# A change to a kernel

A Trainium2 kernel in raw Bass. Each change is traced through the code before it is run; then its result is given, and at the end why.

## The inputs

From the reference program:

~~~python
kernel_name = 'mk_cond_resid_d4_seqx_r4_a2c222'
~~~

The reference program's inputs, by name, type and shape:

~~~text
x: float32 [8, 512, 256]
cond_1024: float32 [8, 256]
L0_cond_W1: float32 [256, 256]
L0_cond_b1: float32 [256]
L0_cond_W2: float32 [256, 256]
L0_cond_b2: float32 [256]
L1_cond_router_W: float32 [512, 8]
L1_cond_router_bias: float32 [8]
L1_cond_w1: float32 [256, 512]
L1_cond_w3: float32 [256, 512]
L1_cond_w2: float32 [512, 256]
L1_cond_W1e: float32 [8, 256, 256]
L1_cond_W2e: float32 [8, 256, 256]
L2_cond_Wx: float32 [256, 1024]
L2_cond_Wh: float32 [256, 1024]
L2_cond_b: float32 [1024]
L3_cond_W: float32 [256, 512]
L3_cond_b: float32 [256]
L3_cond_alpha: float32 [256]
~~~

## The kernel

This version passes the check below. Parts that the changes do not touch are left out, as marked.

~~~python
from contextlib import ExitStack
import numpy as np
import concourse.bass as bass
from concourse import mybir
F32, F16, BF16, U32 = mybir.dt.float32, mybir.dt.float16, mybir.dt.bfloat16, mybir.dt.uint32
ALU = mybir.AluOpType
ACT = mybir.ActivationFunctionType
AX = mybir.AxisListType
B, T, D = 8, 512, 256
P = 128
KD = D // P
STEPS = 16
TOK = STEPS * B
CHUNKS = T // STEPS
PART = STEPS // 2
PTOK = PART * B
PARTS = T // PART
HS, HE, E = 512, 256, 8
HB = KD * B
SCALE = 256.0
SHARED = 2
UNITS = SHARED + E
SUMS = UNITS - 1
ROUTE = 15
LAG = PART + 2
IG_TILES, FO_TILES = (0, 1, 6, 7), (2, 3, 4, 5)
TILES = [("ig", j) for j in range(4)] + [("fo", j) for j in range(4)]
FIRST_UP = STEPS + PART - 1
def base(c):
    return STEPS * c - FIRST_UP
PIECES = {
    -14: [("router",)],
    -1: [("up", 0, 0, 0, 3)],
    0: [("up", 0, 0, 3, 6), ("up", 0, 1), ("up", 0, 2), ("up", 0, 3)],
    2: [("up", 1, 0), ("up", 1, 1), ("up", 1, 2, 0, 3)],
    3: [("up", 1, 2, 3, 6), ("up", 1, 3), ("up", 2, 0), ("up", 2, 1)],
    4: [("down", 0, 0)],
    5: [("down", 0, 1), ("up", 3, 0)],
    6: [("up", 3, 1), ("down", 1, 0), ("down", 1, 1)],
    7: [("down", 2, 0), ("down", 2, 1), ("up", 4, 0)],
    8: [("up", 4, 1), ("down", 3, 0), ("down", 3, 1)],
    9: [("up", 5, 0), ("up", 5, 1)],
    10: [("down", 4, 0), ("down", 4, 1), ("up", 6, 0)],
    11: [("up", 6, 1), ("down", 5, 0), ("down", 5, 1)],
    12: [("up", 7, 0), ("up", 7, 1), ("down", 6, 0)],
    13: [("down", 6, 1), ("up", 8, 0), ("up", 8, 1)],
    14: [("down", 7, 0), ("down", 7, 1), ("up", 9, 0, 0, 5)],
    15: [("up", 9, 0, 5, 6), ("up", 9, 1), ("down", 8, 0), ("down", 8, 1)],
    17: [("down", 9, 0), ("down", 9, 1)],
    18: [("turn",)],
    20: [("gate", 0, 0), ("gate", 0, 1), ("gate", 0, 2), ("gate", 0, 3), ("gate", 0, 4, 0, 2)],
    21: [("gate", 0, 4, 2, 7), ("gate", 0, 5), ("gate", 0, 6)],
    22: [("gate", 0, 7)],
}
for j in range(8):
    PIECES[23 + j] = [("gate", 1, j)] if j < 2 else [("gate", 1, j, 0, 5)] if j == 2 else \
        [("gate", 1, j - 1, 5, 7), ("gate", 1, j, 0, 5 if j < 7 else 7)]
ORDER = {"gate": 0, "up": 1, "down": 2, "first gate": 3, "turn": 4, "router": 5}
UP_END = {0: 0, 1: 3, 2: 4, 3: 6, 4: 8, 5: 9, 6: 11, 7: 12, 8: 13, 9: 15}
GLU_LATE_AT = (1, 4)
HID_HI_LATE_AT = (2, 5)
HID_EARLY_AT, HID_LATE_AT = {1: 5}, {0: 3}
SUM_EARLY_AT = {2: 8, 3: 9, 4: 11, 5: 12, 6: 14, 8: 16, 9: 18}
SUM_LATE_AT = {1: 7, 7: 15}
HID_LO_EARLY_AT = {0: 4, 1: 6}
HID_LO_LATE_AT = {2: 6, 3: 8, 4: 9, 5: 10, 6: 12, 7: 13, 8: 14, 9: 16}
X1_AT, X1_SPLIT_AT, LOGITS_AT, POW_AT, ROUTING_AT = -19, -15, -13, -10, -9
X2_AT, X2_LOW_AT = 19, (19, 20)
Z_AFTER, SCAN_INPUTS_AFTER, Y_AFTER = PART, LAG, LAG + PART + 3
WARM_FROM = base(CHUNKS - 1) + 15
SPARE = {15: 2, 17: 0, 19: 18, 16: 18, 20: 3, 21: 8}
BEGIN, END = base(0) + X1_AT, T - PART + Y_AFTER + 1
FIRST = BEGIN - 1
GLU_SPLIT_AT, GLU_DOWN_SPLIT_AT = (FIRST, base(0) - 12), (2, 4)
UP_SPLIT_AT = (-10, 2, 3, 4, 6, 7, 9, 10)
DOWN_SPLIT_AT = (5, 6, 8, 9, 10, 12, 13, 15)
def live(s):
    return [(c, s - base(c)) for c in range(CHUNKS) if X1_AT <= s - base(c) <= 30]
def part_at(s, after):
    p, more = divmod(s - after, PART)
    return p if more == 0 and 0 <= p < PARTS else None
def wait(eng, sem, count):
    if count > 0:
        eng.wait_ge(sem, count)
def build(nc, x, cond, vec_cols, L0_W1, L0_W2, router_W, router_b, w1, w3, w2, W1e, W2e,
          Wx, Wh, bias_rows, L3_W, out):
    with ExitStack() as ctx:
        def sb(name, shape, dt=F32):
            return ctx.enter_context(nc.sbuf_tensor(name, shape, dt))
        def pb(name, shape):
            return ctx.enter_context(nc.psum_tensor(name, shape, F32))
        def sem(name):
            return ctx.enter_context(nc.semaphore(name))
        def pair(name, shape):
            return sb(name + "_hi", shape, F16), sb(name + "_lo", shape, F16)
        ident = sb("ident", [P, P])
        expert_row = sb("expert_row", [P, E])
        euler = sb("euler", [P, E])
        NB = 5 * KD
        pick = sb("pick", [P, NB], BF16)
        pick_tok = sb("pick_tok", [P, NB, PTOK], BF16)
        gateW1 = sb("gateW1", [P, KD, D])
        gateW2 = sb("gateW2", [P, KD, D])
        vecs = sb("vecs", [P, 3, KD])
        routerW = sb("routerW", [P, 2 * KD, E])
        router_bias = sb("router_bias", [P, E])
# ... lines 107 to 116 left out
        Wx_p, Wh_p = pair("Wx", [P, KD, 4 * D]), pair("Wh", [P, KD, 4 * D])
        router_p = pair("router", [P, KD, E])
        leak_p = pair("leakW", [P, 2 * KD, D])
        keep = sb("keep", [P, KD])
# ... lines 121 to 129 left out
        cond2 = sb("cond2", [P, KD, B])
        cond_tok = sb("cond_tok", [P, KD, STEPS, B])
        pre = sb("pre", [P, 2, KD, B])
        sig = sb("sig", [P, 2, KD, B])
# ... lines 134 to 162 left out
        norm = sb("norm", [P, 1])
        even = sb("even", [P, 1])
        evened = sb("evened", [P, E])
        combine = sb("combine", [P, 2, E])
        gate_sums = sb("gate_sums", [P, 2, 4 * HB])
        cell_gates = sb("cell_gates", [P, 2, 5 * HB])
        parts = sb("parts", [P, 2, HB])
        tanh_c = sb("tanh_c", [P, HB])
        h_both = sb("h_both", [P, 2, KD, 2, B], F16)
        h2 = sb("h2", [P, 2, KD, PART, B])
        s_add = sb("s_add", [P, 2, PART, B, KD, 2])
        s_turn = sb("s_turn", [P, B, KD, 2])
        s_links = sb("s_links", [P, B, KD, 2])
        z_of = [s_add[:, r, :, :, :, 0].rearrange("p t b k -> p k (t b)") for r in range(2)]
        s_pre = s_links[:, :, :, 1].rearrange("p b k -> p k b")
        leaked = sb("leaked", [P, KD, B])
        s_both = sb("s_both", [P, 2, KD, 2, B], F16)
        s_sums = sb("s_sums", [P, KD * B])
        s_hist = sb("s_hist", [P, 2, KD, PART, B])
        y = sb("y", [P, 2, KD, PART, B])
        ig_ps = [pb(f"ig_ps{r}", [P, 2, 4, PTOK]) for r in range(2)]
        fo_ps = [pb(f"fo_ps{r}", [P, 2, 4, PTOK]) for r in range(2)]
        up_ps = [pb(f"up_ps{r}", [P, 4, TOK]) for r in range(2)]
        tok_ps = pb("tok_ps", [P, 512])
        scan_ps = pb("scan_ps", [P, 2, KD, PTOK])
        w_cond, w_gate, w_vecs, w_bias = sem("w_cond"), sem("w_gate"), sem("w_vecs"), sem("w_bias")
        w_router = sem("w_router")
        w_glu, w_glu_down = sem("w_glu"), sem("w_glu_down")
        w_up, w_down = [sem(f"w_up{n}") for n in range(4)], [sem(f"w_down{n}") for n in range(4)]
        w_x, w_h, w_leak = sem("w_x"), sem("w_h"), sem("w_leak")
        w_high, w_low = sem("w_high"), sem("w_low")
        x_here = [sem("x_here0"), sem("x_here1")]
        y_stored = [sem("y_stored0"), sem("y_stored1")]
        consts = sem("consts")
        chain = sem("chain")
        gate_ps_ready, gate_pre, gate_tanh_ready = sem("gate_ps_ready"), sem("gate_pre"), sem("gate_tanh_ready")
        gate_hid, cond_tok_ready, cond_ps_ready = sem("gate_hid"), sem("cond_tok_ready"), sem("cond_ps_ready")
        two_ready = sem("two_ready")
        pick_ready, pick_tok_ready = sem("pick_ready"), sem("pick_tok_ready")
        bias_chain = sem("bias_chain")
        x1_ready, x1_high, x1_low = sem("x1_ready"), sem("x1_high"), sem("x1_low")
        x2_ready, x2_high, x2_low = sem("x2_ready"), sem("x2_high"), sem("x2_low")
        router_done, logits_ready, exp_ready = sem("router_done"), sem("logits_ready"), sem("exp_ready")
        route = sem("route")
        up_done = sem("up_done")
        tanh_ready, glu_half, glu_done = sem("tanh_ready"), sem("glu_half"), sem("glu_done")
        gelu_done, hid_ready = sem("gelu_done"), sem("hid_ready")
        down_done, sum_done, sum_turned = sem("down_done"), sem("sum_done"), sem("sum_turned")
        inputs_done = sem("inputs_done")
        f_done, ig_done, o_done = sem("f_done"), sem("ig_done"), sem("o_done")
        f_summed, ig_summed, o_summed = sem("f_summed"), sem("ig_summed"), sem("o_summed")
        igf_act = sem("igf_act")
        parts_done, cell_done, tanh_done = sem("parts_done"), sem("cell_done"), sem("tanh_done")
        hi_ready, h2_ready, lo_ready = sem("hi_ready"), sem("h2_ready"), sem("lo_ready")
# ... lines 217 to 222 left out
        G = 3 * D
        every = slice(None)
        SPLITS = [("router", router_p, every, every, routerW[:, 0:KD], SCALE, (w_router, 16), FIRST)]
        for q in range(SHARED):
            cols, tiles = slice(2 * P * q, 2 * P * (q + 1)), slice(2 * q, 2 * (q + 1))
            SPLITS += [(f"w1_{q}", w1_p, every, cols, w1_sb, SCALE, (w_glu, 32), GLU_SPLIT_AT[q]),
                       (f"w3_{q}", w3_p, every, cols, w3_sb, SCALE, (w_glu, 32), GLU_SPLIT_AT[q]),
                       (f"w2_{q}", w2_p, tiles, every, w2_sb, SCALE, (w_glu_down, 16), base(0) + GLU_DOWN_SPLIT_AT[q])]
        for e in range(E):
            tiles = slice(KD * e, KD * (e + 1))
            SPLITS += [(f"W1e_{e}", W1e_p, tiles, every, W1e_sb, SCALE, (w_up[e // 2], 16), base(0) + UP_SPLIT_AT[e]),
                       (f"W2e_{e}", W2e_p, tiles, every, W2e_sb, SCALE, (w_down[e // 2], 16),
                        base(0) + DOWN_SPLIT_AT[e])]
        for gate in range(4):
            cols, double = slice(D * gate, D * (gate + 1)), 2 if D * gate == G else 1
            SPLITS += [(f"Wx_{gate}", Wx_p, every, cols, Wx_sb, double * SCALE, (w_x, 16), base(0) + 16 + gate),
                       (f"Wh_{gate}", Wh_p, every, cols, Wh_sb, double * SCALE / 2, (w_h, 16), base(0) + 20 + gate // 2)]
        for n in range(2):
            tiles = slice(KD * n, KD * (n + 1))
            SPLITS += [(("Ws", "Wz")[n], leak_p, tiles, every, leakW, SCALE, (w_leak, 16), 3 + 2 * n)]
        SPLITS.sort(key=lambda split: split[-1])
        def split_count(name):
            return [split[0] for split in SPLITS].index(name) + 1
        def splits_at(s):
            for n, (_, (hi, lo), mid, cols, src, factor, arrival, when) in enumerate(SPLITS):
                if when == s:
                    yield n + 1, src[:, mid, cols], hi[:, mid, cols], lo[:, mid, cols], factor, arrival
        def hid_free(eng, c, q):
            wait(eng, down_done, UNITS * c + q - 2)
        block = ctx.enter_context(nc.Block())
        @block.sync
        def _(sp):
            def load(dst, src, s):
                sp.dma_start(dst, src).then_inc(s, 16)
            def load_x(c):
                wait(sp, x1_ready, c - 1)
                sp.dma_start(x_in[:, c % 2], x[:, :, TOK * c:TOK * (c + 1)]).then_inc(x_here[c % 2], 16)
# ... lines 260 to 273 left out
            for s in range(BEGIN, END + 1):
                for c, v in live(s):
                    if v == X1_AT + 1 and c + 2 < CHUNKS:
                        load_x(c + 2)
                p = part_at(s, Y_AFTER + 1)
                if p is not None:
                    sp.wait_ge(y_ready, KD * (p + 1))
                    sp.dma_start(out[:, :, PTOK * p:PTOK * (p + 1)], y[:, p % 2].rearrange("p k t b -> p k (t b)"))\
# ... lines 282 to 285 left out
        def _(pool):
            pool.memset(ident[:, :], 0.0).then_inc(consts, 1)
            pool.wait_ge(consts, 1)
            pool.affine_select(out=ident[:, :], in_=ident[:, :], compare_op=ALU.not_equal, fill=1.0,
                               base=0, pattern=[[-1, P]], channel_multiplier=1).then_inc(consts, 1)
            pool.iota(expert_row[:, :], pattern=[[1, E]], base=0, channel_multiplier=0,
                      allow_small_or_imprecise_dtypes=True).then_inc(consts, 1)
            pool.memset(euler[:, :], float(np.e)).then_inc(consts, 1)
            pool.memset(bias_parts[:, :], 0.0).then_inc(consts, 1)
            pool.memset(cell_gates[:, 0, 3 * HB:4 * HB], 0.0).then_inc(consts, 1)
            pool.memset(s_turn[:, :, :, :], 0.0).then_inc(consts, 1)
            pool.wait_ge(chain, CH_STATE)
# ... lines 298 to 305 left out
                def link(ins):
                    links[0] += 1
                    ins.then_inc(bias_chain, 1)
                    pool.wait_ge(bias_chain, links[0])
# ... lines 310 to 322 left out
            def behind_h(s):
                if 0 <= s < T - 1:
                    pool.wait_ge(lo_ready, s + 2)
            def behind_s_lo(scan):
                if 0 <= scan < T - 1:
                    pool.wait_ge(s_lo_ready, scan + 2)
            def add_leaked(scan):
                add = s_add[:, scan // PART % 2, scan % PART].rearrange("p b k n -> p k b n")
                pool.wait_ge(z_ready, scan // PART + 1)
                pool.wait_ge(leaked_ready, scan + 1)
                pool.tensor_tensor(add[:, :, :, 1], add[:, :, :, 0], leaked[:, :, :], ALU.add).then_inc(add_ready, 1)
            for s in range(BEGIN, END + 1):
# ... lines 335 to 354 left out
                p = part_at(s, Z_AFTER)
                if p is not None:
                    pool.wait_ge(z_high, p + 1)
                    behind_h(s)
                    pool.tensor_tensor(z_p[1][:, :, :], z_of[p % 2], z_p[0][:, :, :], ALU.subtract).then_inc(z_split, 1)
                for k in range(KD):
                    p = part_at(s, Y_AFTER + k)
                    if p is not None:
                        wait(pool, y_stored[p % 2], 16 * (p // 2))
                        pool.wait_ge(s_hist_ready, PART * (p + 1))
                        behind_h(s)
                        pool.tensor_tensor(y[:, p % 2, k].rearrange("p t b -> p (t b)"), z_of[p % 2][:, k],
                                           s_hist[:, p % 2, k].rearrange("p t b -> p (t b)"), ALU.add)\
                            .then_inc(y_ready, 1)
                for c, v in live(s):
                    if v == POW_AT:
                        pool.wait_ge(logits_ready, c + 1)
# ... lines 372 to 381 left out
        def _(act):
            def load(dst, src, s):
                act.dma_start(dst, src).then_inc(s, 16)
# ... lines 385 to 389 left out
            def split_high(s):
                for _, src, hi, _, factor, arrival in splits_at(s):
                    act.wait_ge(*arrival)
                    act.activation(hi, src, ACT.Copy, scale=factor).then_inc(w_high, 1)
            act.wait_ge(consts, CONSTS)
            act.activation(table_in[:, :], cell_gates[:, 0, 3 * HB:3 * HB + 1], ACT.Gelu)
            for n in range(2):
                act.wait_ge(gate_pre, KD * (n + 1))
                act.activation(sig[:, n], pre[:, n], ACT.Tanh, scale=0.5).then_inc(gate_tanh_ready, 1)
                if n == 0:
                    split_high(FIRST)
            def gelu(s, to):
                for c, v in live(s):
                    for q in range(SHARED, UNITS):
                        if v == UP_END[q] + 1:
                            r, sums = (UNITS * c + q) % 3, up_ps[q % 2][:, 0:2, :].rearrange("p a n -> p (a n)")
                            act.wait_ge(up_done, UNITS * c + q + 1)
                            hid_free(act, c, q)
                            if to == 0:
                                act.activation(hid_p[0][:, r], sums, ACT.Gelu, scale=1.0 / SCALE)
                            else:
                                act.activation(hid[:, r], sums, ACT.Gelu, scale=1.0 / SCALE).then_inc(gelu_done, 1)
            def next_state(scan):
                if not 0 <= scan < T:
                    return
                act.wait_ge(s_pre_done, scan + 1)
                if scan < T - 1:
                    act.activation(s_both[:, (scan + 1) % 2, :, 0, :], s_pre, ACT.Tanh, scale=0.5).then_inc(s_hi_ready, 1)
                act.activation(s_hist[:, scan // PART % 2, :, scan % PART, :], s_pre, ACT.Tanh, scale=0.5)\
                   .then_inc(s_hist_ready, 1)
            for s in range(BEGIN, END + 1):
                scan = s - LAG
                gelu(s, 0)
                next_state(scan - 1)
                split_high(s)
                gelu(s, 1)
                for c, v in live(s):
                    if v == X1_SPLIT_AT:
                        act.wait_ge(x1_ready, c + 1)
                        act.activation(x1_p[0][:, c % 2], x1T[:, c % 3], ACT.Copy).then_inc(x1_high, 1)
                    for q in range(SHARED):
                        if v == UP_END[q] + 1:
                            act.wait_ge(up_done, UNITS * c + q + 1)
                            act.activation(gate_tanh[:, q, :], up_ps[q][:, 0:2, :].rearrange("p a n -> p (a n)"),
                                           ACT.Tanh, scale=0.5 / SCALE).then_inc(tanh_ready, 1)
                    if v == X2_AT:
                        wait(act, inputs_done, c)
                        for half in range(2):
                            toks = slice(PTOK * half, PTOK * (half + 1))
                            act.wait_ge(x2_ready, 2 * c + half + 1)
                            act.activation(x2_p[0][:, :, toks], x2T[:, c % 2, :, toks], ACT.Copy).then_inc(x2_high, 1)
                if 0 <= s < T:
                    now, then = cell_gates[:, s % 2], cell_gates[:, (s + 1) % 2]
                    act.wait_ge(ig_summed, s + 1)
                    act.activation(now[:, 0:3 * HB], gate_sums[:, s % 2, 0:3 * HB], ACT.Tanh, scale=0.5 / SCALE)\
                       .then_inc(igf_act, 1)
                p = part_at(s, Z_AFTER)
                if p is not None:
                    wait(act, scan_in_done, p)
                    act.wait_ge(z_ready, p + 1)
                    act.activation(z_p[0][:, :, :], z_of[p % 2], ACT.Copy).then_inc(z_high, 1)
                if 0 <= s < T:
                    act.wait_ge(o_summed, s + 1)
                    act.activation(now[:, 4 * HB:5 * HB], gate_sums[:, s % 2, 3 * HB:4 * HB], ACT.Tanh,
                                   scale=0.5 / SCALE)
                    act.wait_ge(cell_done, s + 1)
                    act.activation(tanh_c[:, :], then[:, 3 * HB:4 * HB], ACT.Tanh, scale=0.5).then_inc(tanh_done, 1)
                if 0 <= scan < T:
                    act.wait_ge(s_summed, scan + 1)
                    act.activation(s_turn[:, :, :, 1].rearrange("p b k -> p k b"),
                                   s_sums[:, :].rearrange("p (k b) -> p k b", b=B), ACT.Tanh, scale=0.5 / SCALE).then_inc(s_sig, 1)
        @block.vector
        def _(dve):
            links = [0]
            def link(ins):
                links[0] += 1
                ins.then_inc(chain, 1)
                dve.wait_ge(chain, links[0])
            def split_low(s):
                for count, src, hi, lo, factor, arrival in splits_at(s):
                    dve.wait_ge(*arrival)
                    dve.wait_ge(w_high, count)
                    dve.scalar_tensor_tensor(out=lo, in0=src, scalar=factor, in1=hi, op0=ALU.mult,
                                             op1=ALU.subtract).then_inc(w_low, 1)
# ... lines 474 to 477 left out
            for k in range(KD):
                dve.tensor_copy(cond_tok[:, k], condT[:, k].unsqueeze(1).broadcast_to([P, STEPS, B]))\
                   .then_inc(cond_tok_ready, 1)
            dve.wait_ge(w_vecs, 16 * 2)
# ... lines 482 to 490 left out
            for n in range(2):
                dve.wait_ge(gate_ps_ready, n + 1)
                for o in range(KD):
                    dve.tensor_scalar(pre[:, n, o], tok_ps[:, HB * n + B * o:HB * n + B * (o + 1)],
                                      (1.0, 0.5)[n], vecs[:, n, o:o + 1], ALU.mult, ALU.add).then_inc(gate_pre, 1)
                dve.wait_ge(gate_tanh_ready, n + 1)
                if n == 0:
# ... lines 498 to 502 left out
                    split_low(FIRST)
                else:
                    dve.tensor_scalar(two_plus_gate[:, :, :], sig[:, 1], 0.5, 2.5, ALU.mult, ALU.add)\
                       .then_inc(two_ready, 1)
            def routing(c, u):
                def after(n):
                    dve.wait_ge(route, ROUTE * c + n)
                if u == 0:
                    dve.wait_ge(exp_ready, c + 1)
                    dve.tensor_scalar(exp_plus[:, :], exp_neg[:, :], 1.0, None, ALU.add).then_inc(route, 1)
                if u == 1:
                    after(1)
                    dve.reciprocal(scores[:, :], exp_plus[:, :]).then_inc(route, 1)
                if u == 2:
                    after(2)
                    dve.tensor_tensor(biased[:, :], scores[:, :], router_bias[:, :], ALU.add).then_inc(route, 1)
                if u == 3:
                    after(3)
                    dve.tensor_copy(took_wait[:, :], biased[:, 0:1])
                    dve.max(out=best[:, :], in_=biased[:, :]).then_inc(route, 1)
                if u == 4:
                    after(4)
                    dve.tensor_copy(took_wait[:, :], best[:, 0:1])
                    dve.max_index(best_at[:, :], best[:, :], biased[:, :]).then_inc(route, 1)
                if u == 5:
                    after(5)
                    dve.tensor_copy(best_atf[:, :], best_at[:, 0:2]).then_inc(route, 1)
                if u == 6:
                    after(6)
                    dve.tensor_scalar(is_first[:, :], expert_row[:, :], best_atf[:, 0:1], None,
                                      ALU.is_equal).then_inc(route, 1)
                if u == 7:
                    after(7)
                    dve.scalar_tensor_tensor(out=chosen[:, :], in0=expert_row[:, :], scalar=best_atf[:, 1:2],
                                             in1=is_first[:, :], op0=ALU.is_equal, op1=ALU.add).then_inc(route, 1)
                if u == 8:
                    after(8)
                    dve.scalar_tensor_tensor(out=chosen_scores[:, :], in0=scores[:, :], scalar=1.0,
                                             in1=chosen[:, :], op0=ALU.mult, op1=ALU.mult,
                                             accum_out=denom[:, :]).then_inc(route, 1)
                if u == 9:
                    after(9)
                    dve.tensor_scalar(denom_eps[:, :], denom[:, :], 1e-9, None, ALU.add).then_inc(route, 1)
                if u == 10:
                    dve.tensor_scalar(even[:, :], denom[:, :], 1e-9, 0.5, ALU.is_le, ALU.mult).then_inc(route, 1)
                if u == 11:
                    after(10)
                    dve.reciprocal(recip[:, :], denom_eps[:, :]).then_inc(route, 1)
                if u == 12:
                    after(11)
                    dve.tensor_scalar(evened[:, :], chosen[:, :], even[:, 0:1], None, ALU.mult).then_inc(route, 1)
                if u == 13:
                    after(12)
                    dve.scalar_tensor_tensor(out=norm[:, :], in0=denom[:, :], scalar=1e-9, in1=recip[:, :],
                                             op0=ALU.is_gt, op1=ALU.mult).then_inc(route, 1)
                if u == 14:
                    after(14)
                    dve.scalar_tensor_tensor(out=combine[:, c % 2, :], in0=chosen_scores[:, :],
                                             scalar=norm[:, 0:1], in1=evened[:, :], op0=ALU.mult, op1=ALU.add)\
                       .then_inc(route, 1)
# ... lines 563 to 575 left out
            def glu(c, q):
                dve.wait_ge(tanh_ready, SHARED * c + q + 1)
                dve.scalar_tensor_tensor(out=glu_tmp[:, q, :], in0=gate_tanh[:, q, :], scalar=1.0,
                                         in1=up_ps[q][:, 0:2, :].rearrange("p a n -> p (a n)"),
                                         op0=ALU.add, op1=ALU.mult).then_inc(glu_half, 1)
            def glu_hid(c, q, to):
                dve.wait_ge(glu_half, SHARED * c + q + 1)
                hid_free(dve, c, q)
                return dve.scalar_tensor_tensor(out=to[:, (UNITS * c + q) % 3], in0=glu_tmp[:, q, :],
                                                scalar=0.5 / SCALE ** 2,
                                                in1=up_ps[q][:, 2:4, :].rearrange("p a n -> p (a n)"),
                                                op0=ALU.mult, op1=ALU.mult)
            def hid_low(c, q):
                r = (UNITS * c + q) % 3
                if q < SHARED:
                    dve.wait_ge(glu_done, 2 * (SHARED * c + q + 1))
                else:
                    dve.wait_ge(gelu_done, E * c + q - SHARED + 1)
                dve.tensor_tensor(hid_p[1][:, r], hid[:, r], hid_p[0][:, r], ALU.subtract).then_inc(hid_ready, 1)
            def early(s):
                split_low(s)
                p = part_at(s, Z_AFTER)
                if p is not None:
                    c, half = p // 2, p % 2
                    dve.wait_ge(h2_ready, PART * (p + 1))
                    dve.wait_ge(x2_ready, 2 * c + half + 1)
                    wait(dve, y_ready, KD * (p - 1))
                    dve.scalar_tensor_tensor(
                        out=z_of[p % 2], in0=h2[:, p % 2].rearrange("p k t b -> p k (t b)"), scalar=0.5,
                        in1=x2T[:, c % 2, :, PTOK * half:PTOK * (half + 1)], op0=ALU.mult, op1=ALU.add)\
                        .then_inc(z_ready, 1)
                for c, v in live(s):
                    if v == X2_AT:
                        dve.wait_ge(sum_turned, c + 1)
                        dve.wait_ge(router_done, min(c + 3, CHUNKS))
                        sums = tok_ps[:, D:2 * D].rearrange("p (k n) -> p k n", k=KD)
                        for half in range(2):
                            toks = slice(PTOK * half, PTOK * (half + 1))
                            dve.scalar_tensor_tensor(out=x2T[:, c % 2, :, toks], in0=sums[:, :, toks],
                                                     scalar=1.0 / (3.0 * SCALE), in1=x1T[:, c % 3, :, toks],
                                                     op0=ALU.mult, op1=ALU.add).then_inc(x2_ready, 1)
                    for q in SUM_EARLY_AT:
                        if v == SUM_EARLY_AT[q]:
                            sum_unit(c, q)
                    if v == X1_AT:
# ... lines 621 to 623 left out
                        dve.tensor_tensor(x1T[:, c % 3].rearrange("p k (t b) -> p k t b", b=B),
                                          x_in[:, c % 2].rearrange("p k (t b) -> p k t b", b=B),
                                          two_plus_gate[:, :, :].unsqueeze(2).broadcast_to([P, KD, STEPS, B]),
                                          ALU.mult).then_inc(x1_ready, 1)
                    if v == X1_SPLIT_AT and c == 0:
                        dve.wait_ge(x1_high, 1)
                        dve.tensor_tensor(x1_p[1][:, 0], x1T[:, 0], x1_p[0][:, 0], ALU.subtract).then_inc(x1_low, KD)
# ... lines 631 to 636 left out
            def late(s):
                for c, v in live(s):
                    for q in SUM_LATE_AT:
                        if v == SUM_LATE_AT[q]:
                            sum_unit(c, q)
                    for q in range(SHARED):
                        if v == HID_HI_LATE_AT[q] and (c, q) != (0, 0):
                            glu_hid(c, q, hid_p[0]).then_inc(glu_done, 1)
                        if v == GLU_LATE_AT[q]:
                            glu(c, q)
                    if c == 0 and v == GLU_LATE_AT[0]:
                        glu_hid(0, 0, hid_p[0]).then_inc(glu_done, 1)
                        glu_hid(0, 0, hid).then_inc(glu_done, 1)
                    for q in HID_LATE_AT:
                        if v == HID_LATE_AT[q] and (c, q) != (0, 0):
                            glu_hid(c, q, hid).then_inc(glu_done, 1)
                    for q in HID_LO_LATE_AT:
                        if v == HID_LO_LATE_AT[q]:
                            hid_low(c, q)
            def route_step(s):
                for c, v in live(s):
                    if v == LOGITS_AT:
                        dve.wait_ge(router_done, c + 1)
                        dve.scalar_tensor_tensor(out=neg_logits[:, :], in0=tok_ps[:, 0:E], scalar=-1.0 / SCALE,
                                                 in1=cond_logits[:, :], op0=ALU.mult, op1=ALU.subtract)\
                           .then_inc(logits_ready, 1)
                    if ROUTING_AT <= v < ROUTING_AT + ROUTE:
                        routing(c, v - ROUTING_AT)
            def summed(to, ps, tiles, s):
                at = s % PART * B
                return dve.tensor_reduce(gate_sums[:, s % 2, to].rearrange("p (j b) -> p j b", b=B),
                                         ps[:, :, tiles, at:at + B].rearrange("p a j b -> p j b a"), AX.X, ALU.add)
            for s in range(BEGIN, END + 1):
                scan = s - LAG
                early(s)
                if 0 <= s < T:
                    half = s // PART % 2
                    now, then = cell_gates[:, s % 2], cell_gates[:, (s + 1) % 2]
                    dve.wait_ge(f_done, s + 1)
                    summed(slice(2 * HB, 3 * HB), fo_ps[half], slice(0, 2), s).then_inc(f_summed, 1)
                if 0 <= scan - 1 < T - 1:
                    dve.wait_ge(s_hist_ready, scan)
                    dve.tensor_tensor(s_both[:, scan % 2, :, 1, :],
                                      s_hist[:, (scan - 1) // PART % 2, :, (scan - 1) % PART, :],
                                      s_both[:, scan % 2, :, 0, :], ALU.subtract).then_inc(s_lo_ready, 1)
                if 0 <= s < T:
                    dve.wait_ge(ig_done, s + 1)
                    summed(slice(0, 2 * HB), ig_ps[half], slice(0, 4), s).then_inc(ig_summed, 1)
                late(s)
                if 0 <= s < T:
                    pairs = now[:, 0:4 * HB].rearrange("p (a x) -> p a x", a=2)
                    dve.wait_ge(igf_act, s + 1)
                    dve.scalar_tensor_tensor(out=parts[:, :, :], in0=pairs[:, :, 0:HB], scalar=1.0,
                                             in1=pairs[:, :, HB:2 * HB], op0=ALU.add, op1=ALU.mult)\
                       .then_inc(parts_done, 1)
                    dve.wait_ge(o_done, s + 1)
                    summed(slice(3 * HB, 4 * HB), fo_ps[half], slice(2, 4), s).then_inc(o_summed, 1)
                    dve.wait_ge(parts_done, s + 1)
                    dve.scalar_tensor_tensor(out=then[:, 3 * HB:4 * HB], in0=parts[:, 1], scalar=0.5,
                                             in1=parts[:, 0], op0=ALU.mult, op1=ALU.add).then_inc(cell_done, 1)
                if 0 <= scan < T:
                    s_at = scan % PART * B
                    dve.wait_ge(s_done, scan + 1)
# ... lines 700 to 703 left out
                if 0 <= s < T:
                    o = now[:, 4 * HB:5 * HB].rearrange("p (k b) -> p k b", b=B)
                    tc = tanh_c[:, :].rearrange("p (k b) -> p k b", b=B)
                    h_now = h2[:, s // PART % 2, :, s % PART, :]
# ... lines 708 to 725 left out
        def _(pe):
# ... lines 727 to 734 left out
            for n, w, src in ((0, gateW1, condT), (1, gateW2, hid_gate)):
                if n == 1:
                    pe.wait_ge(gate_hid, 1)
                for o in range(KD):
                    for k in range(KD):
                        at = HB * n + B * o
                        ins = mm(tok_ps[:, at:at + B], w[:, k, P * o:P * (o + 1)], src[:, k, :],
                                 start=(k == 0), stop=(k == KD - 1))
                ins.then_inc(gate_ps_ready, 1)
            def add(to, w, a, start=False):
                return mm(to, w, a, start=start, stop=True, skip_group_check=True)
            def add_split(to, W, a, start=False):
                add(to, W[0], a[0], start=start)
                add(to, W[1], a[0])
                return add(to, W[0], a[1])
            def gate_tile(c, half, n, first=0, end=7):
                which, j = TILES[n]
                ps, tile = (ig_ps, IG_TILES[j]) if which == "ig" else (fo_ps, FO_TILES[j])
                toks, cols = slice(PTOK * half, PTOK * (half + 1)), slice(P * tile, P * (tile + 1))
                to = ps[half][:, 0, j, :]
                if n == 0:
                    if c == 0 and half == 0:
                        pe.wait_ge(bias_chain, BIAS_STEPS)
                        pe.wait_ge(pick_tok_ready, 1)
                        pe.wait_ge(w_low, split_count("Wx_3"))
                    pe.wait_ge(x2_low, 2 * c + half + 1)
                if first == 0:
                    add(to, bias_parts[:, :], pick_tok[:, tile], start=(j == 0))
                products = [(k, w_part, a_part) for k in range(KD) for w_part, a_part in ((0, 0), (1, 0), (0, 1))]
                for k, w_part, a_part in products[max(first - 1, 0):end - 1]:
                    ins = add(to, Wx_p[w_part][:, k, cols], x2_p[a_part][:, k, toks])
                if half == 1 and n == len(TILES) - 1 and end == 7:
                    ins.then_inc(inputs_done, 1)
            def scan_inputs(p, o):
                if o == 0:
                    if p == 0:
                        pe.wait_ge(w_low, len(SPLITS))
                    pe.wait_ge(z_split, p + 1)
                    wait(pe, s_summed, PART * p)
                add(scan_ps[:, 0, o, :], bias_parts[:, :], pick_tok[:, 4 * KD + o], start=(o == 0))
                for k in range(KD):
                    ins = add_split(scan_ps[:, 0, o, :], [w[:, KD + k, P * o:P * (o + 1)] for w in leak_p],
                                    [a[:, k] for a in z_p])
                if o == KD - 1:
                    ins.then_inc(scan_in_done, 1)
            def up(c, q, part, first=0, end=6):
                ps = up_ps[q % 2]
                if part == 0 and first == 0:
                    if q == 0:
                        pe.wait_ge(x1_low, KD * (c + 1))
# ... lines 785 to 787 left out
                    elif q < 2 * SHARED:
                        pe.wait_ge(glu_done, 2 * (SHARED * c + q - 1))
                    else:
                        pe.wait_ge(gelu_done, E * c + q - 3)
                if c == 0 and part % 2 == 0 and first == 0:
                    pe.wait_ge(w_low, split_count(f"w{1 if part == 0 else 3}_{q}" if q < SHARED
                                                  else f"W1e_{q - SHARED}"))
                products = [(k, w_part, a_part) for k in range(KD) for w_part, a_part in ((0, 0), (1, 0), (0, 1))]
                for n, (k, w_part, a_part) in list(enumerate(products))[first:end]:
                    if q < SHARED:
                        at = 2 * P * q + P * (part % 2)
                        W = (w1_p, w3_p)[part // 2][w_part][:, k, at:at + P]
                    else:
                        W = W1e_p[w_part][:, KD * (q - SHARED) + k, P * part:P * (part + 1)]
                    ins = add(ps[:, part, :], W, x1_p[a_part][:, c % 2, k], start=(part == 0 and n == 0))
                if part == (3 if q < SHARED else 1) and end == 6:
                    ins.then_inc(up_done, 1)
            def down(c, q, part):
                if part == 0:
                    pe.wait_ge(hid_ready, UNITS * c + q + 1)
                    if q == 0:
                        wait(pe, x2_ready, 2 * c)
                        pe.wait_ge(logits_ready, min(c + 2, CHUNKS))
                    elif q >= SHARED:
                        pe.wait_ge(sum_done, SUMS * c + q - 1)
                    if c == 0:
                        pe.wait_ge(w_low, split_count(f"w2_{q}" if q < SHARED else f"W2e_{q - SHARED}"))
                W = [w[:, 2 * q + part, :] for w in w2_p] if q < SHARED else \
                    [w[:, 2 * (q - SHARED) + part, :] for w in W2e_p]
                ins = add_split(tok_ps[:, 0:D], [h[:, (UNITS * c + q) % 3, TOK * part:TOK * (part + 1)] for h in hid_p],
                                W, start=(part == 0 and q != 1))
                if part == 1:
                    ins.then_inc(down_done, 1)
            def turn(c):
                pe.wait_ge(sum_done, SUMS * (c + 1))
                for h in range(KD):
                    ins = pe.transpose(tok_ps[:, D + P * h:D + P * (h + 1)], moe_sum[:, P * h:P * (h + 1)], ident[:, :])
                ins.then_inc(sum_turned, 1)
            def router(c):
                pe.wait_ge(x1_low, KD * (c + 1))
                if c == 0:
                    pe.wait_ge(w_low, split_count("router"))
                    pe.wait_ge(two_ready, 1)
                for h in range(KD):
                    for x_part, w_part in ((0, 0), (0, 1), (1, 0)):
                        ins = add(tok_ps[:, 0:E], x1_p[x_part][:, c % 2, h], router_p[w_part][:, h],
                                  start=(h == 0 and x_part == w_part))
                ins.then_inc(router_done, 1)
            def fill_pieces(s):
                pieces = [(ORDER["first gate" if v in (20, 25) else piece[0]], c, piece)
                          for c, v in live(s) for piece in PIECES.get(v, [])]
                return sorted(pieces, key=lambda one: one[0])
            def spare_matmuls(s):
                pe.wait_ge(gelu_done, E * CHUNKS - 1)
                v = s - base(CHUNKS - 1)
                count = SPARE.get(v, 8 if part_at(s, SCAN_INPUTS_AFTER) is not None else 15 if v <= 30 else 18)
                if s >= T:
                    count = 12
                for n in range(count):
                    add(up_ps[0][:, n % 4, :], W1e_p[0][:, n % KD, P * (n % 2):P * (n % 2 + 1)],
                        x1_p[0][:, (CHUNKS - 1) % 2, n % KD], start=True)
            def fill(pieces):
                for _, c, piece in pieces:
                    if piece[0] == "gate":
                        gate_tile(c, *piece[1:])
                    elif piece[0] == "up":
                        up(c, *piece[1:])
                    elif piece[0] == "down":
                        down(c, *piece[1:])
                    elif piece[0] == "turn":
                        turn(c)
                    else:
                        router(c)
            for s in range(BEGIN, END + 1):
                scan = s - LAG
                if 0 <= s < T:
                    if s == 0:
                        pe.wait_ge(w_low, split_count("Wh_3"))
                    half, at, h = s // PART % 2, s % PART * B, h_both[:, s % 2]
                    def low_weights(ps, j, tile):
                        for k in range(KD):
                            add(ps[half][:, 0, j, at:at + B], Wh_p[1][:, k, P * tile:P * (tile + 1)], h[:, k, 0, :])
                    def high_weights(ps, j, tile):
                        for k in range(KD):
                            ins = add(ps[half][:, :, j, at:at + B], Wh_p[0][:, k, P * tile:P * (tile + 1)], h[:, k])
                        return ins
                    pe.wait_ge(hi_ready, s + 1)
                    for j in range(2):
                        low_weights(fo_ps, j, FO_TILES[j])
                    for j in range(4):
                        low_weights(ig_ps, j, IG_TILES[j])
                    pe.wait_ge(lo_ready, s + 1)
                    for j in range(2):
                        ins = high_weights(fo_ps, j, FO_TILES[j])
                    ins.then_inc(f_done, 1)
                    for j in range(4):
                        ins = high_weights(ig_ps, j, IG_TILES[j])
                    ins.then_inc(ig_done, 1)
                p = part_at(s, SCAN_INPUTS_AFTER)
                def scan_low():
                    pe.wait_ge(s_hi_ready, scan + 1)
                    for o in range(KD):
                        for k in range(KD):
                            add(scan_ps[:, 0, o, s_at:s_at + B], leak_p[1][:, k, P * o:P * (o + 1)],
                                s_both[:, scan % 2, k, 0, :])
                s_at = scan % PART * B
                pieces = fill_pieces(s)
                if p is not None:
                    scan_inputs(p, 0)
                elif 0 <= scan < T:
                    scan_low()
                if 0 <= s < T:
                    if p is None:
                        ahead = 2 if [piece[0] for _, _, piece in pieces[:2]] == ["gate", "gate"] else 1
                        fill(pieces[:ahead])
                        pieces = pieces[ahead:]
                    pe.wait_ge(f_summed, s + 1)
                    for j in range(2, 4):
                        low_weights(fo_ps, j, FO_TILES[j])
                    for j in range(2, 4):
                        ins = high_weights(fo_ps, j, FO_TILES[j])
                    ins.then_inc(o_done, 1)
                if p is not None:
                    scan_inputs(p, 1)
                    scan_low()
                if 0 <= scan < T:
                    pe.wait_ge(s_lo_ready, scan + 1)
                    for o in range(KD):
                        for k in range(KD):
                            ins = add(scan_ps[:, :, o, s_at:s_at + B], leak_p[0][:, k, P * o:P * (o + 1)],
                                      s_both[:, scan % 2, k])
                    ins.then_inc(s_done, 1)
                fill(pieces)
                if WARM_FROM <= s < T - 1 + LAG:
                    spare_matmuls(s)
CONSTS = 7
CH_STATE = 3
BIAS_STEPS = 10
def kernel(**inputs):
    import concourse.bacc as bacc
    from concourse.bass_utils import run_bass_kernel_spmd
    def rows(a):
        return np.ascontiguousarray(np.asarray(a))
    lstm_b, leak_b = rows(inputs["L2_cond_b"]).reshape(8, P), rows(inputs["L3_cond_b"]).reshape(KD, P)
    bias_rows = np.zeros((P, P), np.float32)
    for row in (0, 32, 64):
        bias_rows[row:row + 8], bias_rows[row + 8:row + 8 + KD] = lstm_b, leak_b
    laid = [
        ("x", rows(inputs["x"]).reshape(B, T, KD, P).transpose(3, 2, 1, 0).reshape(P, KD, T * B)),
        ("cond", rows(inputs["cond_1024"]).T),
        ("vec_cols", np.stack([rows(inputs[name]).reshape(KD, P).T
                               for name in ("L0_cond_b1", "L0_cond_b2", "L3_cond_alpha")], axis=1)),
        ("L0_W1", rows(inputs["L0_cond_W1"]).T),
        ("L0_W2", rows(inputs["L0_cond_W2"]).T),
        ("router_W", inputs["L1_cond_router_W"]),
        ("router_b", inputs["L1_cond_router_bias"]),
        ("w1", inputs["L1_cond_w1"]),
# ... lines 945 to 955 left out
    for name, a in laid:
        a = rows(a)
        arrays[name + "_dram"] = a
        args.append(nc.dram_tensor(name + "_dram", a.shape, mybir.dt.from_np(a.dtype), kind="ExternalInput").ap())
    out = nc.dram_tensor("out_dram", (P, KD, T * B), F32, kind="ExternalOutput").ap()
    build(nc, *args, out)
    got = run_bass_kernel_spmd(nc, [arrays], core_ids=[0]).results[0]["out_dram"]
    return np.ascontiguousarray(got.reshape(P, KD, T, B).transpose(3, 2, 1, 0).reshape(B, T, D))
~~~

## The check

Each version is built for the chip and then run in the instruction-level simulator with its race detector on. The run must end, and the outputs must be finite and agree with the reference within bounds. A version can fail by a data race, a semaphore race, a deadlock, NaN or inf, wrong values, a read of memory that it has not written, or a refusal by the build. The simulator fills memory that was never written with NaN and refuses most reads of bytes that still belong to an earlier tile.

## Change 1, to the kernel above

~~~diff
--- before.py
+++ after.py
@@ -55,6 +55,7 @@
 for j in range(8):
     PIECES[23 + j] = [("gate", 1, j)] if j < 2 else [("gate", 1, j, 0, 5)] if j == 2 else \
         [("gate", 1, j - 1, 5, 7), ("gate", 1, j, 0, 5 if j < 7 else 7)]
+TOK_BANK = ("down", "turn", "router")
 ORDER = {"gate": 0, "up": 1, "down": 2, "first gate": 3, "turn": 4, "router": 5}
 UP_END = {0: 0, 1: 3, 2: 4, 3: 6, 4: 8, 5: 9, 6: 11, 7: 12, 8: 13, 9: 15}
 GLU_LATE_AT = (1, 4)
@@ -79,6 +80,8 @@
 def part_at(s, after):
     p, more = divmod(s - after, PART)
     return p if more == 0 and 0 <= p < PARTS else None
+def sums_in_psum(s):
+    return (s - base(0)) % STEPS not in (4, *SUM_LATE_AT.values())
 def wait(eng, sem, count):
     if count > 0:
         eng.wait_ge(sem, count)
@@ -184,6 +187,9 @@
         fo_ps = [pb(f"fo_ps{r}", [P, 2, 4, PTOK]) for r in range(2)]
         up_ps = [pb(f"up_ps{r}", [P, 4, TOK]) for r in range(2)]
         tok_ps = pb("tok_ps", [P, 512])
+        igf_ps = tok_ps[:, D:D + 3 * HB]
+        def igf_sums(s):
+            return igf_ps if sums_in_psum(s) else gate_sums[:, s % 2, 0:3 * HB]
         scan_ps = pb("scan_ps", [P, 2, KD, PTOK])
         w_cond, w_gate, w_vecs, w_bias = sem("w_cond"), sem("w_gate"), sem("w_vecs"), sem("w_bias")
         w_router = sem("w_router")
@@ -441,7 +447,7 @@
                 if 0 <= s < T:
                     now, then = cell_gates[:, s % 2], cell_gates[:, (s + 1) % 2]
                     act.wait_ge(ig_summed, s + 1)
-                    act.activation(now[:, 0:3 * HB], gate_sums[:, s % 2, 0:3 * HB], ACT.Tanh, scale=0.5 / SCALE)\
+                    act.activation(now[:, 0:3 * HB], igf_sums(s), ACT.Tanh, scale=0.5 / SCALE)\
                        .then_inc(igf_act, 1)
                 p = part_at(s, Z_AFTER)
                 if p is not None:
@@ -664,7 +670,8 @@
                         routing(c, v - ROUTING_AT)
             def summed(to, ps, tiles, s):
                 at = s % PART * B
-                return dve.tensor_reduce(gate_sums[:, s % 2, to].rearrange("p (j b) -> p j b", b=B),
+                sums = gate_sums[:, s % 2, to] if to.stop > 3 * HB else igf_sums(s)[:, to]
+                return dve.tensor_reduce(sums.rearrange("p (j b) -> p j b", b=B),
                                          ps[:, :, tiles, at:at + B].rearrange("p a j b -> p j b a"), AX.X, ALU.add)
             for s in range(BEGIN, END + 1):
                 scan = s - LAG
@@ -672,6 +679,9 @@
                 if 0 <= s < T:
                     half = s // PART % 2
                     now, then = cell_gates[:, s % 2], cell_gates[:, (s + 1) % 2]
+                    for c, v in live(s):
+                        if v == X2_AT:
+                            dve.wait_ge(x2_ready, 2 * (c + 1))
                     dve.wait_ge(f_done, s + 1)
                     summed(slice(2 * HB, 3 * HB), fo_ps[half], slice(0, 2), s).then_inc(f_summed, 1)
                 if 0 <= scan - 1 < T - 1:
@@ -846,8 +856,10 @@
                 for n in range(count):
                     add(up_ps[0][:, n % 4, :], W1e_p[0][:, n % KD, P * (n % 2):P * (n % 2 + 1)],
                         x1_p[0][:, (CHUNKS - 1) % 2, n % KD], start=True)
-            def fill(pieces):
+            def fill(s, pieces):
                 for _, c, piece in pieces:
+                    if piece[0] in TOK_BANK and 0 <= s < T and sums_in_psum(s):
+                        pe.wait_ge(igf_act, s + 1)
                     if piece[0] == "gate":
                         gate_tile(c, *piece[1:])
                     elif piece[0] == "up":
@@ -899,7 +911,9 @@
                 if 0 <= s < T:
                     if p is None:
                         ahead = 2 if [piece[0] for _, _, piece in pieces[:2]] == ["gate", "gate"] else 1
-                        fill(pieces[:ahead])
+                        if sums_in_psum(s) and pieces and pieces[0][2][0] in TOK_BANK:
+                            ahead = 0
+                        fill(s, pieces[:ahead])
                         pieces = pieces[ahead:]
                     pe.wait_ge(f_summed, s + 1)
                     for j in range(2, 4):
@@ -917,7 +931,7 @@
                             ins = add(scan_ps[:, :, o, s_at:s_at + B], leak_p[0][:, k, P * o:P * (o + 1)],
                                       s_both[:, scan % 2, k])
                     ins.then_inc(s_done, 1)
-                fill(pieces)
+                fill(s, pieces)
                 if WARM_FROM <= s < T - 1 + LAG:
                     spare_matmuls(s)
 CONSTS = 7
~~~

### Trace

1. The diff, hunk by hunk.
- `TOK_BANK` names the pieces whose matmuls write `tok_ps`: down, turn, router.
- `sums_in_psum(s)` is false when (s+23)%16 is 4, 7 or 15, since `base(0)` = -23.
- `igf_ps` is `tok_ps[:, 256:304]`. `igf_sums(s)` picks that or the old SBUF slice `gate_sums[:, s % 2, 0:48]`.
- The ACT tanh reads `igf_sums(s)`.
- `summed` writes the f and i/g sums to `igf_sums(s)`; the o sums stay in `gate_sums`.
- DVE gains `wait_ge(x2_ready, 2 * (c + 1))` at v = 19, before the f sum.
- `fill(s, pieces)` adds `pe.wait_ge(igf_act, s + 1)` before TOK_BANK pieces. `ahead` becomes 0 if the first piece is one of them and the sums are in PSUM.
- Both `fill` calls pass s.

2. Operands. HB = 16. For f, `to` = slice(32,48) and stop 48 is not above 48, so it goes to `igf_sums(s)[:, 32:48]`, rearranged to (2,8). For i/g, `to` is slice(0,32), giving (4,8). For o, stop 64 keeps `gate_sums`. ACT reads columns 0:48, all rewritten every step. The PSUM writes are fp32 by VectorE with a single PSUM input, which is legal. `tok_ps` has 512 fp32, one bank, so columns 256..303 are in bounds. No new space is used.

3. Who else uses this bank? PE in the step loop: down (0:256), turn (256:512), router (0:8). DVE in the step loop: `sum_unit` (its body left out), the x2 reads of 256:512, and the logits read of 0:8. The Trainium skill's PSUM page says two different engines in one bank and quadrant collide even at disjoint columns, reads against reads included, so order is needed between all PE, DVE and ACT uses.

4. PE against the DVE writes of step s. Could a down of step s-1 still write when DVE stores the f sum? DVE first runs `dve.wait_ge(f_done, s + 1)`. The increment is on a matmul issued after all pieces of step s-1, and the TensorE page says matmuls start and complete in program order. At s = 0 the same wait covers the pieces of s = -1 and the prologue. That direction is ordered.

5. PE pieces of step s against the window from the f write to the ACT read. PE after `f_done` does i/g tiles, scan matmuls, up or gate pieces: other banks. A TOK_BANK piece meets `pe.wait_ge(igf_act, s + 1)`. `igf_act` is incremented once per step by the tanh that reads the sums, and that tanh waits for `ig_summed`, so the wait covers the f write, the i/g write and the read.

6. Steps without PSUM sums, residues 4, 7, 15. There a down may run with no such wait. Could the ACT read of step s-1 be in flight? PE passed `hi_ready >= s + 1`, which is for the state of step s; that state needs `tanh_c` of s-1, behind `cell_done`, itself behind DVE's `wait_ge(igf_act, s)`. The read has ended. The next PSUM sum is behind `f_done >= s + 2`. Ordered.

7. Residue of each DVE read against the ACT read. Early `sum_unit` runs before this step's sums, and DVE waited `igf_act` in the previous step. ACT starts its read only after `ig_summed`, from a later instruction of the strict FIFO queue. Late `sum_unit`, v = 7 and 15, falls between `ig_summed` and the igf wait, just where ACT could be reading; both residues are excluded, so ACT reads SBUF then. `route_step` appears nowhere between `early(s)` and the igf wait in printed lines; its call is in left-out lines after that wait. The logits read at v = -13 is therefore beyond `igf_act`. `glu` and `glu_hid` in `late` read `up_ps`, other banks.

8. Does a sum overwrite the turned output before x2 is made? Turn is at v = 18 (residue 2). Example c = 1: base -7, s = 11. `igf_act >= 12` passes, then the transposes write 256:512. At s = 12, v = 19, `early` waits `sum_turned >= 2`, reads both halves and increments `x2_ready` to 4. The added wait is `2 * (1 + 1)` = 4, then comes the f write. For c = 0, v = 19 is s = -4, where no sums exist. Last: c = 31, base 473, turn s = 491, x2 s = 492, wait 64 = 2*32. The data is consumed first, and the DVE read-before-write has an explicit wait.

9. Written bits. Down with `start=True` clears bits over the whole bank and no data. DVE writes do not alter bits. Could the turn add onto the igf sums left in 256:304? In `down`, q = 9 part 0 has start true at v = 17, clearing the bits of columns 256..511; DVE does not set them again, and each transpose covers its own columns. Either start setting of the transpose overwrites. Down accumulation lives in 0:256, untouched by igf.

10. Order changes by `ahead = 0`. Walk residues: 0 up; 1 down 9 first (v = 17); 2 up first, then turn, router; 3 up; 4 down then first gate, but sums are in SBUF; 5 to 14 a gate or up sorts before any down; 15 up before down. Residue 1 means s = 10, 26, ..., where p is not None, so all filling was already late. In the last chunk at v = 18, s = 491, only turn remains: it moves to the second fill, behind `s_done`. Its consumer is in step 492. No piece order within PE's tok work changes. When `ahead` is 2, both are gates.

11. Deadlock: PE blocks on `igf_act >= s + 1` in the second fill. By then `f_done`, `ig_done`, `o_done`, `s_done` of step s are issued. What can DVE wait for before `ig_summed`? Early sums: units 2,3,4,5,6,8,9 at v = 8,9,11,12,14,16,18, whose downs are at 7,8,10,11,13,15,17, all a step earlier. X2 at 19 needs turn at 18 and the router of c+2 at its v = -14, the same earlier step. `s_hist_ready >= scan` comes from ACT's `next_state(scan - 1)`, needing the previous DVE step.

12. ACT before its igf tanh: `gelu` at v = 5,7,9,10,12,13,14,16 needs down units -1,0,1,2,3,4,5,6, done at v = 1,5,6,7,10 or earlier for the first six, 11 and 13 for the last two. None is in the same step. `up_done` comes from a step earlier by `UP_END[q] + 1`. `inputs_done >= c` was met at the previous chunk's v = 30, four steps or more before. For p not None, PE's `scan_inputs` precedes the fill and needs `z_split`, a matter of earlier steps. No cycle. For s outside 0..511 the new wait is skipped.

13. Igf buffer reuse. The PSUM copy is single where `gate_sums` had two. Step s+1's f write follows DVE's `wait_ge(igf_act, s + 1)` of step s, so the single buffer suffices. Spare matmuls write `up_ps[0]`, another bank.

14. Weighing. No collision, overwrite or cycle was found. The riskiest access is ACT's read of `tok_ps[:, 256:304]` beside PE and DVE users; it is closed by `pe.wait_ge(igf_act, s + 1)` and the excluded residues 7 and 15. What remains is the left-out part of `early`, `sum_unit` and the route call. The forecast is a pass.

Verdict before the run: it passes the check (chance of passing: 86 in 100).

### Result

The version passed the check.

## Why change 1 passed

A near version failed with a data race:

~~~text
PsumBankConflict: PSUM bank conflict (core 0): Activation READ(tok_ps) and the earlier DVE READ(tok_ps) both use PSUM bank 6, partitions 0-31, and nothing orders them: the earlier instruction is DVE instruction #128 and engine Activation is only synchronized with DVE instructions through #127.
Prior Instruction I-12037 : DVE TensorCopy wait:S[down_done]>=12 out=[dt.float32@moe_sum_set:[[256, 128], [1, 256]]] in=[dt.float32@tok_ps_set:[[512, 128], [1, 256]]]  update:S[sum_done]++1
[cut]
~~~

From that version to this one:

~~~diff
--- before.py
+++ after.py
@@ -82,5 +82,5 @@
     return p if more == 0 and 0 <= p < PARTS else None
 def sums_in_psum(s):
-    return (s - base(0)) % STEPS != 4
+    return (s - base(0)) % STEPS not in (4, *SUM_LATE_AT.values())
 def wait(eng, sem, count):
     if count > 0:
@@ -680,4 +680,7 @@
                     half = s // PART % 2
                     now, then = cell_gates[:, s % 2], cell_gates[:, (s + 1) % 2]
+                    for c, v in live(s):
+                        if v == X2_AT:
+                            dve.wait_ge(x2_ready, 2 * (c + 1))
                     dve.wait_ge(f_done, s + 1)
                     summed(slice(2 * HB, 3 * HB), fo_ps[half], slice(0, 2), s).then_inc(f_summed, 1)
~~~

The new ACT read of `igf_sums(s)` shares a bank with every other user of `tok_ps`. It waits only for `act.wait_ge(ig_summed, s + 1)`. Between that increment and `dve.wait_ge(igf_act, s + 1)`, DVE runs `late(s)`, whose `SUM_LATE_AT` entries at v = 7 and 15 call `sum_unit`. Nothing holds ACT and DVE apart there, so this version makes `sums_in_psum` false in those steps; ACT then reads `gate_sums` in SBUF.

The near version excluded only residue 4. Its message names a DVE TensorCopy from `tok_ps` to `moe_sum_set`, behind `down_done` >= 12. Twelve downs means chunk 1, unit 1: v = 7, s = 0, residue (0 + 23) % 16 = 7. ACT was synchronised with DVE through #127, likely the i/g sum, and the copy is #128. Adding `*SUM_LATE_AT.values()` removes that pair, and the same one at 15.

The deciding rule is in the Trainium skill's PSUM page and in the message: two engines on one bank and quadrant need an order, two reads included. Elsewhere the order comes, among others, from `f_done`, `hi_ready`, DVE's own waits for `igf_act` and `x2_ready`, the in-order DVE queue behind `ig_summed`, and PE's `pe.wait_ge(igf_act, s + 1)` before `TOK_BANK` pieces.

On a chip. No chip run of this version is shown, and a pass in the simulator leaves that open.

The trace in hindsight. The forecast was right. Step 7 decided it: it placed the late `sum_unit` between `ig_summed` and the igf wait, "just where ACT could be reading", and found both residues excluded. Step 5 closed the PE side and step 8 the overwrite of the turned output. Recounted: the downs behind the early sums end at 7, 8, 10, 11, 13, 15, 17; turn is at s = 491 and x2 at s = 492 for the last chunk.

Step 7 rested on left-out lines for `sum_unit` and the `route_step` call, and step 6 on the unprinted increment of `hi_ready`. The pass settles these doubts for the simulator's check.

To carry over. When a buffer moves into a PSUM bank that others use, list every access by another engine, reads too, between the producer's increment and the wait for the consumer, and check each loop position where a conditional access falls in that window.
